# A change to a kernel

A Trainium2 kernel in raw Bass. Each change is traced through the code before it is run; then its result is given, and at the end why.

## The inputs

From the reference program:

~~~python
kernel_name = 'mk_sandwich_d1_jaxref_r8_631e5f'
~~~

The reference program's inputs, by name, type and shape:

~~~text
L0_attn_x: float32 [4, 512, 256]
L0_attn_Wq1: float32 [256, 128]
L0_attn_Wq2: float32 [128, 512]
L0_attn_Wk1: float32 [256, 128]
L0_attn_Wk2: float32 [128, 512]
L0_attn_Wv: float32 [256, 512]
L0_attn_Wo: float32 [512, 256]
L0_attn_norm_w: float32 [512]
L0_ffn_W1: float32 [6, 1024, 256]
L0_ffn_B1: float32 [6, 1024]
L0_ffn_W2: float32 [6, 256, 1024]
L0_ffn_B2: float32 [6, 256]
L0_ffn_LN_G: float32 [5, 256]
L0_ffn_LN_B: float32 [5, 256]
~~~

## The kernel

This version passes the check below. Lines that stand in the diff are not repeated here, as marked.

~~~python
import concourse.bass as bass
from concourse import mybir
from contextlib import ExitStack
NT = 4
# ... lines 5 to 19 stand in the diff
    ALU = mybir.AluOpType
    ACT = mybir.ActivationFunctionType
    ctx = ExitStack()
    with ctx:
        def sb(name, shape, dt=f32):
# ... lines 25 to 32 stand in the diff
        HF = sb("HF", [128, 3, TOK])
        HH = sb("HH", [128, HR, TOK], f32r)
        HL = sb("HL", [128, HR, TOK], f32r)
        GB = sb("GB", [128, 2, 3, 256])
        B20 = sb("B20", [128, 256])
# ... lines 38 to 45 stand in the diff
        ONE = sb("ONE", [128, 1])
        MH = sb("MH", [128, 4])
        ST = sb("ST", [128, NT, 4, 6])
        MV = sb("MV", [128, NT, 4, 2])
        VE = sb("VE", [128, NT, 4])
        RS = sb("RS", [128, NT, 4])
# ... lines 52 to 67 stand in the diff
        raw = {"q1": R[:, 3, 0, :], "k1": R[:, 3, 1, :],
               "q2": R[:, 3, 2:4, :].rearrange("p a n -> p (a n)"),
               "k2": R[:, 2, 0:2, :].rearrange("p a n -> p (a n)"),
               "v": R[:, 1, :, :].rearrange("p a n -> p (a n)"),
               "o": STG[:, 0, :]}
        size = {"q1": 256, "k1": 256, "q2": 512, "k2": 512, "v": 1024, "o": 1024}
        srcs = {"q1": wq1, "k1": wk1, "q2": wq2, "k2": wk2, "v": wv, "o": wo}
        for c in range(4):
            load(-100 + c, X[:, 0, c, :], x[0][:, c, :], (f"ldx0{c}",),
                 engine="sync" if c % 2 == 0 else "scalar")
        for i, w in enumerate(("q1", "k1", "q2", "k2", "v")):
            load(-90 + i, raw[w], srcs[w], ("ldw_" + w,), engine="scalar" if i < 3 else "sync")
        load(-95, ID[:, :], ident_in, ("ldid",))
        for t in range(1, NT):
            load(-80 + t, X[:, t, :, :], x[t], (f"ldx{t}",))
        load(-85, NW[:, :], nw, ("ldnw",))
        load(-84, raw["o"], srcs["o"], ("ldw_o",))
        load(-70, B1[:, :], b1, ("ldb1",))
        load(-69, B20[:, :], b2[0:1, :].to_broadcast([128, 256]), ("ldb2",))
        op("vector", -100, [], lambda e: e.memset(ONE[:, :], 1.0), ("one",))
        op("gpsimd", -100, [], lambda e: e.memset(MH[:, :], -0.5), ("mhalf",))
        def split(key, src, hi, lo, name, ready, hi_waits=(), lo_waits=(), lo_engine="gpsimd"):
            op("scalar", key, [*ready, *hi_waits],
# ... lines 91 to 106 stand in the diff
            return b, i, src, 1024 * i
# ... lines 108 to 116 stand in the diff
                prev = p - SR
                freed = [("wo_lo",)] if prev == 0 else [("wp_lo", prev)]
            load(key - 12 if b else -60 + i, STG[:, slot, :], src, (f"ldp{slot}", p), freed)
            if b == 0:
                free = []
            elif b == 1:
                free = [("proj", NT - 1, 3)]
            else:
                free = [("mm2", 4 * (b - 2) + 3, 7)]
            hi, lo = WH[:, b % 2, a:a + 1024], WL[:, b % 2, a:a + 1024]
            op("scalar", key, [(f"ldp{slot}", p), *free],
               lambda e, hi=hi, slot=slot: e.activation(hi, STG[:, slot, :], ACT.Copy), ("wp_hi", p))
            op("gpsimd", key + 1.5, [("wp_hi", p), (f"ldp{slot}", p), *free],
               lambda e, hi=hi, lo=lo, slot=slot: e.tensor_tensor(lo, STG[:, slot, :],
# ... lines 131 to 137 stand in the diff
        def stats(key, name, t, src, ready, gap=0.0):
            for c in range(4):
                op("vector", key + gap * c, [w for w in ready(c)],
                   lambda e, c=c: e.bn_stats(ST[:, t, c, :], src[:, c, :]), (name + "_st", t, c))
            for c in range(4):
                op("vector", key + gap * 4 + 0.01 * c, [(name + "_st", t, c)],
                   lambda e, c=c: e.bn_aggr(MV[:, t, c, :], ST[:, t, c, :]), (name + "_mv", t, c))
            op("gpsimd", key + gap * 4 + 0.5, [(name + "_mv", t, 3)],
               lambda e: e.tensor_scalar(VE[:, t, :], MV[:, t, :, 1], EPS_LN, 1.0, ALU.add, ALU.mult),
               (name + "_ve", t))
            op("gpsimd", key + gap * 4 + 0.6, [(name + "_ve", t), ("mhalf",)],
               lambda e: e.tensor_tensor(RS[:, t, :], VE[:, t, :], MH[:, :], ALU.pow),
               (name + "_rs", t))
        def norm(key, name, t, dst, src, gap=0.0, extra=()):
            for c in range(4):
                op("vector", key + gap * c, [(name + "_rs", t), *extra],
# ... lines 154 to 182 stand in the diff
                todo += [(sl, mh), (sh, ml), (sh, mh)]
            for i, (s, m) in enumerate(todo):
                r = e.matmul(dst, s, m, start=first and i == 0, stop=last and i == len(todo) - 1)
            return r
        def w_att(name, a, n):
# ... lines 188 to 352 stand in the diff
            stats(E + 1.5 * sp, name, t, R[:, t], lambda c, n=n: [("y", n, c // 2)], 1.3 * sp)
            norm(E + 9 * sp, name, t, R[:, t], R[:, t], 1.3 * sp)
            if b < NB - 1:
                for i, (nm, o) in enumerate((("mulg", ALU.mult), ("addb", ALU.add))):
                    for c in range(4):
                        wait = ([("ldg%d" % (b % 2), b, 2), (name + "_nm", t, c)] if i == 0 else [("mulg", n, c)])
# ... lines 359 to 365 stand in the diff
                                                                GB[:, b % 2, 2, :], ALU.add),
                       ("addb2", n + 4) if c == 3 else None)
            else:
                for c in range(4):
                    eng = "gpsimd" if c % 2 else "vector"
                    op(eng, E + 5 + 0.01 * c, [(name + "_nm", t, c)],
                       lambda e, t=t, c=c: e.tensor_tensor(R[:, t, c, :], R[:, t, c, :], X[:, t, c, :], ALU.add),
                       (f"fin{c % 2}", t, c))
# ... lines 374 to 381 stand in the diff
            for key, _, waits, emit, done, step in q:
                if done is None:
                    continue
                s = done[0]
                if s not in sems:
                    sems[s] = [ctx.enter_context(nc.semaphore("s_" + s)), 0]
                    owner[s] = e
# ... lines 389 to 402 stand in the diff
                        eng.wait_ge(sems[s][0], v)
                last = emit(eng)
                if done is not None:
                    last.then_inc(sems[done[0]][0], step)
        block = ctx.enter_context(nc.Block())
        @block.sync
        def _(eng):
            issue(eng, "sync")
        @block.scalar
        def _(eng):
            issue(eng, "scalar")
        @block.vector
        def _(eng):
            issue(eng, "vector")
        @block.gpsimd
        def _(eng):
            issue(eng, "gpsimd")
        @block.tensor
        def _(eng):
            issue(eng, "tensor")
def kernel(**inputs):
    import numpy as np
    import concourse.bacc as bacc
    from concourse.bass_utils import run_bass_kernel_spmd
    a = {k[3:]: np.asarray(v) for k, v in inputs.items()}
    feat = {
        "x": a["attn_x"].reshape(4, 4, 128, 256).transpose(0, 2, 1, 3),
        "wq1": a["attn_Wq1"].reshape(2, 128, 128).transpose(1, 0, 2).reshape(128, 256),
        "wk1": a["attn_Wk1"].reshape(2, 128, 128).transpose(1, 0, 2).reshape(128, 256),
        "wq2": a["attn_Wq2"],
        "wk2": a["attn_Wk2"],
        "wv": a["attn_Wv"].reshape(2, 128, 512).transpose(1, 0, 2).reshape(128, 1024),
        "wo": a["attn_Wo"].reshape(4, 128, 256).transpose(1, 0, 2).reshape(128, 1024),
        "nw": a["attn_norm_w"].reshape(4, 128).T,
        "w1": a["ffn_W1"].transpose(0, 2, 1).reshape(6, 2, 128, 1024).transpose(0, 2, 1, 3).reshape(6, 128, 2048),
        "b1": a["ffn_B1"].reshape(6, 8, 128).transpose(2, 0, 1).reshape(128, 48),
        "w2": a["ffn_W2"].transpose(0, 2, 1).reshape(6, 8, 128, 256).transpose(0, 2, 1, 3).reshape(6, 128, 2048),
        "b2": a["ffn_B2"],
        "lng": a["ffn_LN_G"],
        "lnb": a["ffn_LN_B"],
        "ident": np.eye(128, dtype=np.float32),
    }
    nc = bacc.Bacc("TRN2", target_bir_lowering=False, num_devices=1)
    arrays, args = {}, []
    for name, v in feat.items():
        v = np.ascontiguousarray(v)
        arrays[f"in_{name}"] = v
        args.append(nc.dram_tensor(f"in_{name}", v.shape, mybir.dt.from_np(v.dtype), kind="ExternalInput").ap())
    out = nc.dram_tensor("out_0", (4, 128, 4, 256), mybir.dt.float32, kind="ExternalOutput").ap()
    sandwich(nc, *args, out)
    r = run_bass_kernel_spmd(nc, [arrays], core_ids=[0])
    got = np.asarray(r.results[0]["out_0"])
    return got.transpose(0, 2, 1, 3).reshape(4, 512, 256)
~~~

## The check

Each version is built for the chip and then run in the instruction-level simulator with its race detector on. The run must end, and the outputs must be finite and agree with the reference within bounds. A version can fail by a data race, a semaphore race, a deadlock, NaN or inf, wrong values, a read of memory that it has not written, or a refusal by the build. The simulator fills memory that was never written with NaN and refuses most reads of bytes that still belong to an earlier tile.

## Change 1, to the kernel above

~~~diff
--- before.py
+++ after.py
@@ -5,15 +5,19 @@
 NB = 6
 TOK = 512
 LAG = 3
-ZR = 4
-GR = 3
-HR = 6
-SR = 3
-T_ATT = 25.0
-T_STEP = 2.62
-T_FF0 = 4 * T_ATT + 28.0
+RING = 4
+XR = 3
+HR = 4
+SR = 2
 EPS_LN = 1e-5
 EPS_RMS = 1e-6
+A_AT = [0.0, 26.0, 54.0, 94.0]
+A_LONG = [26.0, 28.0, 40.0, 40.0]
+F_AT = 58.0
+F_MIX = 5.1
+F_STEP = 2.62
+def f_key(g):
+    return F_AT + F_MIX * min(g, 16) + F_STEP * max(g - 16, 0)
 def sandwich(nc, x, wq1, wk1, wq2, wk2, wv, wo, nw, w1, b1, w2, b2, lng, lnb, ident_in, out):
     f32 = mybir.dt.float32
     f32r = mybir.dt.float32r
@@ -25,8 +29,8 @@
             return ctx.enter_context(nc.sbuf_tensor(name, shape, dt))
         X = sb("X", [128, NT, 4, 256])
         R = sb("R", [128, NT, 4, 256])
-        XH = sb("XH", [128, NT, 2, TOK], f32r)
-        XL = sb("XL", [128, NT, 2, TOK], f32r)
+        XH = sb("XH", [128, XR, 2, TOK], f32r)
+        XL = sb("XL", [128, XR, 2, TOK], f32r)
         WH = sb("WH", [128, 2, 4096], f32r)
         WL = sb("WL", [128, 2, 4096], f32r)
         STG = sb("STG", [128, SR, 1024])
@@ -38,8 +42,12 @@
         FB = sb("FB", [128, TOK])
         AB = sb("AB", [128, 2, TOK])
         KB = sb("KB", [128, 2, TOK])
-        QB = sb("QB", [128, 2, TOK])
-        SB = sb("SB", [128, 2, TOK])
+        QB = sb("QB", [128, 4, TOK])
+        SB = sb("SB", [128, 4, TOK])
+        UH = sb("UH", [128, 2, TOK], f32r)
+        UL = sb("UL", [128, 2, TOK], f32r)
+        OH = sb("OH", [128, 2, TOK], f32r)
+        OL = sb("OL", [128, 2, TOK], f32r)
         B1 = sb("B1", [128, NB * 8])
         NW = sb("NW", [128, 4])
         ID = sb("ID", [128, 128])
@@ -52,16 +60,17 @@
         MS = sb("MS", [128, NT, 4])
         RI = sb("RI", [128, NT, 4])
         BK = [ctx.enter_context(nc.psum_tensor(f"BK{i}", [128, TOK], f32)) for i in range(8)]
-        ZB = [BK[0], BK[1], BK[2], BK[3]]
-        TB = BK[4]
-        PA = [BK[5], BK[6]]
-        RB = BK[7]
-        GBK = [BK[0], BK[1], BK[2]]
-        ACC = [[BK[5], BK[6]], [BK[7], BK[3]]]
+        PA = [BK[4], BK[5]]
+        ACC = [[BK[6], BK[7]], [BK[4], BK[5]]]
         queues = {e: [] for e in ("sync", "scalar", "vector", "gpsimd", "tensor")}
         sems, place = {}, {}
+        ring_op, ring_free = [], {}
+        bank_of, slot_of, slot_prior = {}, {}, {}
         def op(engine, key, waits, emit, done=None, step=1):
             queues[engine].append((key, len(queues[engine]), waits, emit, done, step))
+        def product(key, waits, emit, done, freed):
+            ring_free[done] = freed
+            op("tensor", key, [*waits, ("ring", done)], lambda e: emit(e, bank_of[done]), done)
         def load(key, dst, src, name, waits=(), engine="sync"):
             op(engine, key, waits, lambda e: e.dma_start(dst, src), name, 16)
         AW = {"q1": 0, "k1": 256, "q2": 512, "k2": 1024, "v": 1536, "o": 2560}
@@ -91,16 +100,16 @@
                lambda e: e.activation(hi, src, ACT.Copy), (name + "_hi",))
             op(lo_engine, key + 0.5, [(name + "_hi",), *ready, *lo_waits],
                lambda e: e.tensor_tensor(lo, src, hi.bitcast(f32), ALU.subtract), (name + "_lo",))
-        for i, w in enumerate(("q1", "k1", "q2", "k2", "v")):
+        for w, key in (("q1", -60), ("k1", -59), ("q2", -12.6), ("k2", -12.4), ("v", -12.2)):
             a = AW[w]
-            split(-60 + i, raw[w], WH[:, 1, a:a + size[w]], WL[:, 1, a:a + size[w]], "w" + w,
-                  [("ldw_" + w,)], lo_engine="vector" if i < 2 else "gpsimd")
-        op("gpsimd", -40, [("ldw_o",), ("ldnw",)],
+            split(key, raw[w], WH[:, 1, a:a + size[w]], WL[:, 1, a:a + size[w]], "w" + w,
+                  [("ldw_" + w,)], lo_engine="vector" if w in ("q1", "k1") else "gpsimd")
+        op("gpsimd", -2, [("ldw_o",), ("ldnw",)],
            lambda e: e.tensor_tensor(STG[:, 0, :].rearrange("p (m n) -> p m n", m=4),
                                      STG[:, 0, :].rearrange("p (m n) -> p m n", m=4),
                                      NW[:, :].unsqueeze(2).to_broadcast([128, 4, 256]), ALU.mult),
            ("wo_scaled",))
-        split(-2, raw["o"], WH[:, 1, 2560:3584], WL[:, 1, 2560:3584], "wo", [("wo_scaled",)])
+        split(0.5, raw["o"], WH[:, 1, 2560:3584], WL[:, 1, 2560:3584], "wo", [("wo_scaled",)])
         def piece(p):
             b, i = (p - 1) // 4, (p - 1) % 4
             src = (w1 if i < 2 else w2)[b][:, (i % 2) * 1024:(i % 2) * 1024 + 1024]
@@ -108,9 +117,11 @@
         for p in range(1, 1 + 4 * NB):
             b, i, src, a = piece(p)
             if b == 0:
-                key = 22.0 + 9.0 * i
+                key = 10.0 + 10.0 * i
             else:
-                key = T_FF0 + T_STEP * 8 * (4 * (b - 1)) + 12.0 + 14.0 * i
+                key = f_key(32 * (b - 1)) + 12.0 + 14.0 * i
+                if b == 1:
+                    key = A_AT[3] + A_LONG[3] + 8.0 + 12.0 * i
             slot = p % SR
             freed = []
             if p >= SR:
@@ -131,7 +142,7 @@
                                                                   hi.bitcast(f32), ALU.subtract),
                ("wp_lo", p))
         for b in range(NB - 1):
-            key = -10.0 + b if b < 2 else T_FF0 + T_STEP * 32 * (b - 1) + 20
+            key = -10.0 + b if b < 2 else f_key(32 * (b - 1)) + 20
             free = [("addb2", 4 * (b - 2) + 7)] if b >= 2 else []
             for i, v in enumerate((lng[b:b + 1, :], lnb[b:b + 1, :], b2[b + 1:b + 2, :])):
                 load(key + 0.01 * i, GB[:, b % 2, i, :], v.to_broadcast([128, 256]), (f"ldg{b % 2}", b, i), free)
@@ -154,29 +165,25 @@
                    lambda e, c=c: e.tensor_scalar(dst[:, c, :], src[:, c, :], MV[:, t, c, 0:1],
                                                   RS[:, t, c:c + 1], ALU.subtract, ALU.mult),
                    (name + "_nm", t, c))
-        def turn(key, name, t, ready, free_x, gap=1.2):
+        def turn(key, name, t, ready, last_use, gap=1.2):
+            slots.append((key, (name, t), last_use))
             for k in range(2):
-                turns.append((key + gap * k, name, t, k))
-                def tr(e, k=k):
+                def tr(e, bank, k=k):
                     for c in range(4):
-                        m = e.transpose(TB[:, c * 128:(c + 1) * 128], R[:, t, c, k * 128:(k + 1) * 128], ID[:, :])
+                        m = e.transpose(bank[:, c * 128:(c + 1) * 128], R[:, t, c, k * 128:(k + 1) * 128], ID[:, :])
                     return m
-                op("tensor", key + gap * k, [*ready, ("ldid",), ("bank free", name, t, k)], tr, ("turn", name, t, k))
-                op("scalar", key + gap * k + 0.8, [("turn", name, t, k), *free_x],
-                   lambda e, k=k: e.activation(XH[:, t, k, :], TB[:, :], ACT.Copy), ("xhi", name, t, k))
-                op("vector", key + gap * k + 1.5, [("xhi", name, t, k), *free_x],
-                   lambda e, k=k: e.tensor_tensor(XL[:, t, k, :], TB[:, :], XH[:, t, k, :].bitcast(f32),
-                                                  ALU.subtract), ("xlo", name, t, k))
-        turns = []
-        ring, ring_last = [], {}
-        def zbank(name):
-            i = len(ring)
-            ring.append(name)
-            return ZB[i % ZR], ([READER[ring[i - ZR][0]](*ring[i - ZR][1:])] if i >= ZR else [])
-        READER = {"u": lambda t, q: ("ulo", t, q),
-                  "zk": lambda t, m: ("f", t, m),
-                  "zq": lambda t, m: ("q", t, m),
-                  "v": lambda t, m: ("kv", t, m)}
+                ev = ("turn", name, t, k)
+                product(key + gap * k, [*ready, ("ldid",)], tr, ev, ("xlo", name, t, k))
+                op("scalar", key + gap * k + 0.8, [ev, ("slot", name, t)],
+                   lambda e, k=k, ev=ev: e.activation(XH[:, slot_of[name, t], k, :], bank_of[ev][:, :], ACT.Copy),
+                   ("xhi", name, t, k))
+                op("vector", key + gap * k + 1.5, [("xhi", name, t, k), ("slot", name, t)],
+                   lambda e, k=k, ev=ev: e.tensor_tensor(XL[:, slot_of[name, t], k, :], bank_of[ev][:, :],
+                                                         XH[:, slot_of[name, t], k, :].bitcast(f32), ALU.subtract),
+                   ("xlo", name, t, k))
+        slots = []
+        def xt(name, t, k):
+            return XH[:, slot_of[name, t], k, :], XL[:, slot_of[name, t], k, :]
         def mm3(e, dst, pairs, first=True, last=True, fresh=None):
             todo = []
             for (sh, sl), (mh, ml) in pairs:
@@ -188,165 +195,158 @@
             a += AW[name]
             return WH[:, 1, a:a + n], WL[:, 1, a:a + n]
         for t in range(NT):
-            A = t * T_ATT
+            A, LONG = A_AT[t], A_LONG[t]
             x_in = (lambda c: [(f"ldx0{c}",)]) if t == 0 else (lambda c, t=t: [(f"ldx{t}",)])
             stats(A - 16, "l1", t, X[:, t], x_in, 0.5)
             raw_done = {0: [], 1: [("wv_lo",)], 2: [("wk2_lo",)], 3: [("wq1_lo",), ("wk1_lo",), ("wq2_lo",)]}[t]
             norm(A - 11, "l1", t, R[:, t], X[:, t], 0.5, raw_done)
-            turn(A - 7.5, "l1", t, [("l1_nm", t, 3)], [])
-            par = t % 2
+            turn(A - 7.5, "l1", t, [("l1_nm", t, 3)], ("v", t, 3))
             for q in range(2):
                 w = ("q1", "k1")[q]
-                bank, free = zbank(("u", t, q))
-                hu, lu = HH[:, 2 + 2 * par + q, :], HL[:, 2 + 2 * par + q, :]
-                def up(e, w=w, bank=bank, t=t):
-                    return mm3(e, bank[:, :], [(w_att(w, 128 * k, 128), (XH[:, t, k, :], XL[:, t, k, :]))
-                                               for k in range(2)])
-                op("tensor", A - 3 + q, [("xlo", "l1", t, 1), (f"w{w}_lo",), *free], up, ("u", t, q))
-                zfree = [] if t < 2 else [("zq" if q == 0 else "zk", t - 2, 3)]
-                op("scalar", A - 2 + q, [("u", t, q), *zfree],
-                   lambda e, hu=hu, bank=bank: e.activation(hu, bank[:, :], ACT.Copy), ("uhi", t, q))
-                op("vector", A - 1.4 + q, [("uhi", t, q), *zfree],
-                   lambda e, hu=hu, lu=lu, bank=bank: e.tensor_tensor(lu, bank[:, :], hu.bitcast(f32), ALU.subtract),
-                   ("ulo", t, q))
+                ev = ("u", t, q)
+                def up(e, bank, w=w, t=t):
+                    return mm3(e, bank[:, :], [(w_att(w, 128 * k, 128), xt("l1", t, k)) for k in range(2)])
+                product(A - 3 + q, [("xlo", "l1", t, 1), (f"w{w}_lo",)], up, ev, ("ulo", t, q))
+                ufree = [] if t < 1 else [("zq" if q == 0 else "zk", t - 1, 3)]
+                op("scalar", A - 2 + q, [ev, *ufree],
+                   lambda e, q=q, ev=ev: e.activation(UH[:, q, :], bank_of[ev][:, :], ACT.Copy), ("uhi", t, q))
+                op("vector", A - 1.4 + q, [("uhi", t, q), *ufree],
+                   lambda e, q=q, ev=ev: e.tensor_tensor(UL[:, q, :], bank_of[ev][:, :],
+                                                         UH[:, q, :].bitcast(f32), ALU.subtract), ("ulo", t, q))
             for m in range(4):
-                M = A + T_ATT / 4 * m
+                ev = ("zq", t, m)
+                product(A + 0.8 * m, [("ulo", t, 0), ("wq2_lo",)],
+                        lambda e, bank, m=m: mm3(e, bank[:, :], [(w_att("q2", 128 * m, 128), (UH[:, 0, :], UL[:, 0, :]))]),
+                        ev, ("zc", t, m))
+                used = [(n, t - 1, m) for n in ("osq", "ohi", "olo")] if t else []
+                op("vector", A + 0.9 + 0.8 * m, [ev, *used],
+                   lambda e, m=m, ev=ev: e.tensor_copy(QB[:, m, :], bank_of[ev][:, :]), ("zc", t, m))
+                op("scalar", A + 4.5 + 0.01 * m, [("zc", t, m)],
+                   lambda e, m=m: e.activation(QB[:, m, :], QB[:, m, :], ACT.Silu), ("q", t, m))
+            for m in range(4):
+                M = A + 2.0 + (LONG - 2) / 4 * m
                 i = 4 * t + m
                 p = i % 2
                 def before(name, d=2, i=i):
                     return [(name, (i - d) // 4, (i - d) % 4)] if i >= d else []
-                banks = {}
-                for z, (kind, w, q) in enumerate((("zk", "k2", 1), ("zq", "q2", 0), ("v", "v", None))):
-                    bank, free = zbank((kind, t, m))
-                    banks[kind] = bank
-                    if q is not None:
-                        src = (HH[:, 2 + 2 * par + q, :], HL[:, 2 + 2 * par + q, :])
-                        pairs = [(w_att(w, 128 * m, 128), src)]
-                        rdy = [("ulo", t, q)]
-                    else:
-                        pairs = [(w_att(w, 512 * k + 128 * m, 128), (XH[:, t, k, :], XL[:, t, k, :]))
-                                 for k in range(2)]
-                        rdy = []
-                    op("tensor", M + 0.8 * z, [*rdy, (f"w{w}_lo",), *free],
-                       lambda e, bank=bank, pairs=pairs: mm3(e, bank[:, :], pairs), (kind, t, m))
-                zk, zq, v = banks["zk"], banks["zq"], banks["v"]
-                ab, kb, qb, hb = AB[:, p, :], KB[:, p, :], QB[:, p, :], SB[:, p, :]
-                op("scalar", M + 1.0, [("zk", t, m), *before("k", 1)],
-                   lambda e, zk=zk: e.activation(FB[:, :], zk[:, :], ACT.Sigmoid), ("f", t, m))
-                op("scalar", M + 1.7, [("f", t, m), *before("scan")],
-                   lambda e, ab=ab: e.activation(ab, FB[:, :], ACT.Sigmoid), ("a", t, m))
-                op("scalar", M + 2.4, [("f", t, m), *before("scan")],
-                   lambda e, kb=kb: e.activation(kb, FB[:, :], ACT.Sigmoid, scale=-1.0), ("k", t, m))
-                op("scalar", M + 3.1, [("zq", t, m), *before("ohi"), *before("osq"), *before("olo")],
-                   lambda e, qb=qb, zq=zq: e.activation(qb, zq[:, :], ACT.Sigmoid), ("sq", t, m))
-                op("vector", M + 3.3, [("v", t, m), ("k", t, m)],
-                   lambda e, kb=kb, v=v: e.tensor_tensor(kb, v[:, :], kb, ALU.mult), ("kv", t, m))
-                op("vector", M + 4.0, [("sq", t, m)],
-                   lambda e, qb=qb, zq=zq: e.tensor_tensor(qb, zq[:, :], qb, ALU.mult), ("q", t, m))
-                op("vector", M + 4.8, [("kv", t, m), ("a", t, m), *before("rms")],
+                zk, v = ("zk", t, m), ("v", t, m)
+                product(M, [("ulo", t, 1), ("wk2_lo",)],
+                        lambda e, bank, m=m: mm3(e, bank[:, :], [(w_att("k2", 128 * m, 128), (UH[:, 1, :], UL[:, 1, :]))]),
+                        zk, ("t1", t, m))
+                product(M + 1.0, [("xlo", "l1", t, 1), ("wv_lo",)],
+                        lambda e, bank, m=m, t=t: mm3(e, bank[:, :], [(w_att("v", 512 * k + 128 * m, 128), xt("l1", t, k))
+                                                                      for k in range(2)]),
+                        v, ("kv", t, m))
+                ab, kb, qb, hb = AB[:, p, :], KB[:, p, :], QB[:, m, :], SB[:, m, :]
+                op("scalar", M + 1.0, [zk, *before("t2", 1)],
+                   lambda e, zk=zk: e.activation(FB[:, :], bank_of[zk][:, :], ACT.Tanh, scale=0.5), ("t1", t, m))
+                op("vector", M + 1.5, [("t1", t, m)],
+                   lambda e: e.tensor_scalar(FB[:, :], FB[:, :], 0.25, 0.25, ALU.mult, ALU.add), ("f4", t, m))
+                op("scalar", M + 1.7, [("f4", t, m), *before("scan")],
+                   lambda e, kb=kb: e.activation(kb, FB[:, :], ACT.Tanh), ("t2", t, m))
+                op("gpsimd", M + 2.4, [("t2", t, m), *before("scan")],
+                   lambda e, ab=ab, kb=kb: e.tensor_scalar(ab, kb, 0.5, 0.5, ALU.mult, ALU.add), ("a", t, m))
+                op("vector", M + 3.3, [v, ("a", t, m)],
+                   lambda e, kb=kb, v=v: e.scalar_tensor_tensor(kb, kb, -1.0, bank_of[v][:, :], ALU.add, ALU.mult),
+                   ("kv", t, m))
+                op("vector", M + 4.8, [("kv", t, m), ("a", t, m)] + ([("rms", t - 1)] if t else []),
                    lambda e, ab=ab, kb=kb, hb=hb: e.tensor_tensor_scan(hb, ab, kb, 0.0, ALU.mult, ALU.add),
                    ("scan", t, m))
-                op("gpsimd", M + 6.4, [("scan", t, m), ("q", t, m)],
+                op("gpsimd", M + 6.0, [("scan", t, m), ("q", t, m)],
                    lambda e, qb=qb, hb=hb: e.tensor_tensor(qb, qb, hb, ALU.mult), ("o", t, m))
+                op("scalar", M + 7.4, [("o", t, m), *before("proj")],
+                   lambda e, qb=qb, p=p: e.activation(OH[:, p, :], qb, ACT.Copy), ("ohi", t, m))
                 op("scalar", M + 8.0, [("o", t, m)],
                    lambda e, qb=qb, hb=hb: e.activation(hb, qb, ACT.Square), ("osq", t, m))
-                op("scalar", M + 8.6, [("o", t, m), *before("proj")],
-                   lambda e, qb=qb, p=p: e.activation(HH[:, p, :], qb, ACT.Copy), ("ohi", t, m))
-                op("vector", M + 9.3, [("o", t, m), ("ohi", t, m), *before("proj")],
-                   lambda e, qb=qb, p=p: e.tensor_tensor(HL[:, p, :], qb, HH[:, p, :].bitcast(f32), ALU.subtract),
+                op("vector", M + 8.1, [("o", t, m), ("ohi", t, m), *before("proj")],
+                   lambda e, qb=qb, p=p: e.tensor_tensor(OL[:, p, :], qb, OH[:, p, :].bitcast(f32), ALU.subtract),
                    ("olo", t, m))
-                def rms(e, hb=hb, m=m):
-                    for c in range(4):
-                        r = e.matmul(RB[:, c:c + 1], hb[:, c * 128:(c + 1) * 128], ONE[:, :],
-                                     start=(m == 0 and c == 0), stop=(m == 3), skip_group_check=True)
-                    return r
-                op("tensor", M + 9.8, [("osq", t, m), ("one",)] + ([("ms", t - 1)] if m == 0 and t else []),
-                   rms, ("rms", t, m))
                 def proj(e, p=p, m=m):
                     wh, wl = w_att("o", 256 * m, 256)
                     for c in range(4):
-                        oh, ol = (h[:, p, c * 128:(c + 1) * 128] for h in (HH, HL))
+                        oh, ol = (h[:, p, c * 128:(c + 1) * 128] for h in (OH, OL))
                         dst = PA[c // 2][:, (c % 2) * 256:(c % 2) * 256 + 256]
                         for i, (s, w) in enumerate(((ol, wh), (oh, wl), (oh, wh))):
                             r = e.matmul(dst, s, w, start=(m == 0 and c % 2 == 0 and i == 0),
                                          stop=(m == 3 and i == 2), skip_group_check=True)
                     return r
-                op("tensor", M + 10.3, [("olo", t, m), ("ohi", t, m), ("wo_lo",)]
+                op("tensor", M + 8.8, [("olo", t, m), ("ohi", t, m), ("wo_lo",)]
                    + ([("pev", t - 1, 3)] if m == 0 and t else []), proj, ("proj", t, m))
-            Z = A + T_ATT * 0.75 + 12.5
-            op("vector", Z, [("rms", t, 3)],
-               lambda e, t=t: e.tensor_scalar(MS[:, t, :], RB[:, 0:4], 1.0 / 512, EPS_RMS, ALU.mult, ALU.add),
-               ("ms", t))
-            op("gpsimd", Z + 0.2, [("ms", t), ("mhalf",)],
+            def rms(e, bank):
+                for m in range(4):
+                    for c in range(4):
+                        r = e.matmul(bank[:, c:c + 1], SB[:, m, c * 128:(c + 1) * 128], ONE[:, :],
+                                     start=(m == 0 and c == 0), stop=(m == 3), skip_group_check=True)
+                return r
+            Z = M + 8.9
+            product(Z, [("osq", t, 3), ("one",)], rms, ("rms", t), ("ms", t))
+            op("vector", Z + 0.3, [("rms", t)],
+               lambda e, t=t: e.tensor_scalar(MS[:, t, :], bank_of["rms", t][:, 0:4], 0.25 / 512, EPS_RMS,
+                                              ALU.mult, ALU.add), ("ms", t))
+            op("gpsimd", Z + 0.5, [("ms", t), ("mhalf",)],
                lambda e, t=t: e.tensor_tensor(RI[:, t, :], MS[:, t, :], MH[:, :], ALU.pow), ("ri", t))
             for c in range(4):
-                op("vector", Z + 1 + 0.4 * c, [("ri", t), ("proj", t, 3), ("turn", "l1", t, 1)],
+                op("vector", Z + 1.6 + 0.3 * c, [("ri", t), ("proj", t, 3), ("turn", "l1", t, 1)],
                    lambda e, t=t, c=c: e.tensor_scalar(R[:, t, c, :], PA[c // 2][:, (c % 2) * 256:(c % 2) * 256 + 256],
-                                                       RI[:, t, c:c + 1], None, ALU.mult), ("pev", t, c))
+                                                       RI[:, t, c:c + 1], -0.5, ALU.mult, ALU.mult), ("pev", t, c))
             stats(Z + 3, "l2", t, R[:, t], lambda c, t=t: [("pev", t, c)], 0.4)
             norm(Z + 6.5, "l2", t, R[:, t], R[:, t], 0.3)
             op("gpsimd", Z + 8, [("l2_nm", t, 3)],
                lambda e, t=t: e.tensor_tensor(X[:, t, :, :], X[:, t, :, :], R[:, t, :, :], ALU.add), ("x1", t))
-            stats(Z + 11, "l3", t, X[:, t], lambda c, t=t: [("x1", t)], 0.4)
-            norm(Z + 14, "l3", t, R[:, t], X[:, t], 0.3)
-            turn(Z + 15.5, "l3", t, [("l3_nm", t, 3)], [("v", t, 3)])
+            stats(Z + 10.5, "l3", t, X[:, t], lambda c, t=t: [("x1", t)], 0.4)
+            norm(Z + 13.5, "l3", t, R[:, t], X[:, t], 0.3)
+            turn(Z + 15, "l3", t, [("l3_nm", t, 3)], ("mm1", t, 7))
             for c in range(4):
                 op("gpsimd", Z + 17.5 + 0.01 * c, [("turn", "l3", t, 1)],
                    lambda e, t=t, c=c: e.tensor_tensor(R[:, t, c, :], R[:, t, c, :], B20[:, :], ALU.add),
                    ("addb2", t) if c == 3 else None)
-        last_q = ("q", NT - 1, 3)
         for n in range(4 * NB):
             b, t = n // 4, n % 4
-            S = T_FF0 + 8 * T_STEP * n
             src = "l3" if b == 0 else f"f{b - 1}"
+            acc = 0 if n < 2 else (n + 1) % 2
             for j in range(8):
-                K = S + T_STEP * j
                 g = 8 * n + j
+                K = f_key(g)
                 def at(name, d, g=g):
                     return [(name, (g - d) // 8, (g - d) % 8)] if g >= d else []
-                bank = GBK[g % GR]
-                free = at("ghi", GR)
-                if g < GR:
-                    free = [("f", NT - 1, 3), ("q", NT - 1, 3), ("kv", NT - 1, 3)]
-                def mm1(e, bank=bank, b=b, t=t, j=j):
+                ev = ("mm1", n, j)
+                def mm1(e, bank, b=b, t=t, j=j, src=src):
                     return mm3(e, bank[:, :], [((WH[:, b % 2, 1024 * k + 128 * j:1024 * k + 128 * j + 128],
                                                  WL[:, b % 2, 1024 * k + 128 * j:1024 * k + 128 * j + 128]),
-                                                (XH[:, t, k, :], XL[:, t, k, :])) for k in range(2)])
-                op("tensor", K, [("xlo", src, t, 1), ("wp_lo", 2 + 4 * b), *free], mm1, ("mm1", n, j))
+                                                xt(src, t, k)) for k in range(2)])
+                product(K, [("xlo", src, t, 1), ("wp_lo", 2 + 4 * b)], mm1, ev, ("ghi", n, j))
                 hf, hs = g % 3, g % HR
                 bias = B1[:, 8 * b + j:8 * b + j + 1]
-                att = [("proj", NT - 1, 3)] if g < HR else []
                 op("scalar", K + 1.5, [("mm1", n, j), *at("hlo", 3), ("ldb1",)],
-                   lambda e, bank=bank, hf=hf, bias=bias: e.activation(HF[:, hf, :], bank[:, :], ACT.Gelu, bias=bias),
+                   lambda e, ev=ev, hf=hf, bias=bias: e.activation(HF[:, hf, :], bank_of[ev][:, :], ACT.Gelu, bias=bias),
                    ("gf", n, j))
-                op("scalar", K + 2.2, [("mm1", n, j), *at("mm2", HR), *att],
-                   lambda e, bank=bank, hs=hs, bias=bias: e.activation(HH[:, hs, :], bank[:, :], ACT.Gelu, bias=bias),
+                op("scalar", K + 2.2, [("mm1", n, j), *at("mm2", HR)],
+                   lambda e, ev=ev, hs=hs, bias=bias: e.activation(HH[:, hs, :], bank_of[ev][:, :], ACT.Gelu, bias=bias),
                    ("ghi", n, j))
-                op("vector", K + 2.9, [("gf", n, j), ("ghi", n, j), *at("mm2", HR), *att],
+                op("vector", K + 2.9, [("gf", n, j), ("ghi", n, j), *at("mm2", HR)],
                    lambda e, hf=hf, hs=hs: e.tensor_tensor(HL[:, hs, :], HF[:, hf, :], HH[:, hs, :].bitcast(f32),
                                                            ALU.subtract), ("hlo", n, j))
-                def mm2(e, b=b, n=n, j=j, hs=hs):
+                def mm2(e, b=b, n=n, j=j, hs=hs, acc=acc):
                     a = 2048 + 256 * j
                     wh, wl = WH[:, b % 2, a:a + 256], WL[:, b % 2, a:a + 256]
                     for c in range(4):
                         oh, ol = (h[:, hs, c * 128:(c + 1) * 128] for h in (HH, HL))
-                        dst = ACC[n % 2][c // 2][:, (c % 2) * 256:(c % 2) * 256 + 256]
+                        dst = ACC[acc][c // 2][:, (c % 2) * 256:(c % 2) * 256 + 256]
                         for i, (s, w) in enumerate(((ol, wh), (oh, wl), (oh, wh))):
                             r = e.matmul(dst, s, w, start=(j == 0 and c % 2 == 0 and i == 0),
                                          stop=(j == 7 and i == 2), skip_group_check=True)
                     return r
                 free = []
                 if j == 0:
-                    free = ([("y", n - 2, 1)] if n >= 2 else
-                            [("pev", NT - 1, 3)] if n == 0 else
-                            [("ms", NT - 1), ("kv", NT - 1, 3), ("q", NT - 1, 3), ("f", NT - 1, 3)])
-                op("tensor", K + T_STEP * LAG + 1.3, [("hlo", n, j), ("ghi", n, j), ("wp_lo", 4 + 4 * b), *free],
+                    free = ([] if n == 0 else [("y", 0, 1)] if n == 1 else
+                            [("pev", NT - 1, 3)] if n == 2 else [("y", 1, 1)] if n == 3 else [("y", n - 2, 1)])
+                op("tensor", f_key(g + LAG) + 1.3, [("hlo", n, j), ("ghi", n, j), ("wp_lo", 4 + 4 * b), *free],
                    mm2, ("mm2", n, j))
-            E = S + T_STEP * (7 + LAG) + 3.0
+            E = f_key(8 * n + 7 + LAG) + 3.0
             for h in range(2):
                 op("vector", E + 0.7 * h, [("mm2", n, 7), ("addb2", n)],
-                   lambda e, n=n, t=t, h=h: e.tensor_tensor(
-                       R[:, t, 2 * h:2 * h + 2, :].rearrange("p a n -> p (a n)"), ACC[n % 2][h][:, :],
+                   lambda e, n=n, t=t, h=h, acc=acc: e.tensor_tensor(
+                       R[:, t, 2 * h:2 * h + 2, :].rearrange("p a n -> p (a n)"), ACC[acc][h][:, :],
                        R[:, t, 2 * h:2 * h + 2, :].rearrange("p a n -> p (a n)"), ALU.add), ("y", n, h))
             name = f"f{b}"
             sp = 1.0 if b < NB - 1 else 0.3
@@ -359,7 +359,7 @@
                         op("gpsimd", E + 14 + 3 * i + 0.5 * c, wait,
                            lambda e, t=t, c=c, b=b, i=i, o=o: e.tensor_tensor(R[:, t, c, :], R[:, t, c, :],
                                                                               GB[:, b % 2, i, :], o), (nm, n, c))
-                turn(E + 20, name, t, [("addb", n, 3)], [("mm1", n, 7)], 2.6)
+                turn(E + 20, name, t, [("addb", n, 3)], ("mm1", n + 4, 7), 2.6)
                 for c in range(4):
                     op("gpsimd", E + 24 + 0.5 * c, [("turn", name, t, 1)],
                        lambda e, t=t, c=c, b=b: e.tensor_tensor(R[:, t, c, :], R[:, t, c, :],
@@ -374,8 +374,6 @@
                     op("sync", E + 6 + 0.01 * c, [(f"fin{c % 2}", t, c)],
                        lambda e, t=t, c=c: e.dma_start(out[t][:, c, :], R[:, t, c, :]), ("stored", t, c), 16)
         op("sync", 1e9, [("stored", NT - 1, 3)], lambda e: None)
-        in_order = sorted(turns)
-        prior = {("bank free", *b[1:]): ("xlo", *a[1:]) for a, b in zip(in_order, in_order[1:])}
         order = {e: sorted(q, key=lambda o: (o[0], o[1])) for e, q in queues.items()}
         owner = {}
         for e, q in order.items():
@@ -389,14 +387,29 @@
                 assert owner[s] == e, s
                 sems[s][1] += step
                 place[done] = sems[s][1]
+        for _, _, waits, _, done, _ in order["tensor"]:
+            if done in ring_free:
+                bank_of[done] = BK[len(ring_op) % RING]
+                ring_op.append(done)
+        ring_prior = {d: ring_free[ring_op[i - RING]] for i, d in enumerate(ring_op) if i >= RING}
+        slots.sort()
+        for i, (_, who, last_use) in enumerate(slots):
+            slot_of[who] = i % XR
+            if i >= XR:
+                slot_prior[who] = slots[i - XR][2]
+        def resolve(w):
+            if w[0] == "ring":
+                return ring_prior.get(w[1])
+            if w[0] == "slot":
+                return slot_prior.get(w[1:])
+            return w
         def issue(eng, name):
             seen = {}
             for key, _, waits, emit, done, step in order[name]:
                 for w in waits:
-                    if w[0] == "bank free":
-                        if w not in prior:
-                            continue
-                        w = prior[w]
+                    w = resolve(w)
+                    if w is None:
+                        continue
                     s, v = w[0], place[w]
                     if seen.get(s, 0) < v:
                         seen[s] = v
~~~

### Trace

1. The hunks, in order.
- Constants: `RING = 4`, `XR = 3`, `HR = 4`, `SR = 2`, `A_AT`, `A_LONG`, `f_key`.
- Buffers: XH and XL get 3 slots, QB and SB get 4, and UH, UL, OH, OL are new.
- PSUM: ring BK[0..3], PA = BK[4], BK[5], ACC = [BK6, BK7] and [BK4, BK5].
- `product` defers bank choice and its free event through `("ring", done)`.
- Splits and piece keys move; `turn` takes `last_use` and fills `slots`.
- The attention body is rewritten: tanh for sigmoid, a single `rms` product.
- The FFN uses `f_key`, `acc` and ring banks; `turn` gives `("mm1", n + 4, 7)`.
- The end builds `bank_of`, `slot_of`, `slot_prior` and `resolve`.

2. Space. In bytes per partition: X and R 32768, XH and XL 24576, WH and WL 65536, STG 8192, HF 6144, HH and HL 16384, GB 6144, B20 1024, FB 2048, AB and KB 8192, QB and SB 16384, UH to OL 16384. These sum to 203776. ID, B1, ST and the other small ones add about 1500, giving about 205300. The Trainium skill's SBUF page puts the usable amount near 208 KiB, which is 212992, so it fits. PSUM stays at 8 banks.

3. STG with two slots. Does piece 2 overwrite the raw `wo` in slot 0? Its load has prev = 0 and waits `("wo_lo",)`, and `wo_lo` itself follows `wo_hi`. Piece 3 waits `wp_lo` 1. Piece 1 goes to slot 1, which holds no raw weight. Closed.

4. Operands. `scalar_tensor_tensor(kb, kb, -1.0, bank_of[v]...)` is a vector instruction with one PSUM tensor input, which the PSUM page allows. The gpsimd `tensor_scalar(ab, kb, ...)` touches SBUF only. The values agree too: sigmoid(z) = 0.5 + 0.5 tanh(z/2), f4 = f/2, t2 = tanh(f/2), a = 0.5 + 0.5 t2. Then kb = (t2 - 1)v = -2kv, so the output is scaled by -2; `0.25 / 512` and `-0.5` undo that.

5. Ring frees. A bank is reusable after `xlo`, `ulo`, `zc`, `t1`, `kv`, `ms` or `ghi`. `turn` is read by `xhi`, then by `xlo`, which waits on it. `mm1` is read by `gf` and `ghi` on ScalarE, whose queue the skill calls strict FIFO, with `ghi` second. Each product's last reader is therefore named.

6. ACC. n = 0 and n = 1 use BK6/BK7, and n = 1 waits `("y", 0, 1)`. n = 2 moves to BK4/BK5 after `("pev", 3, 3)`. n = 3 waits `("y", 1, 1)`, and n = 4 waits `("y", 2, 1)`. These match the previous user of each pair.

7. XH slots: sort the keys. l1 turns sit at `A - 7.5`: -7.5, 18.5, 46.5, 86.5. For l3, Z = M + 8.9 with M = A + 2 + 0.75(LONG - 2): M = 20, 47.5, 84.5, 124.5; Z = 28.9, 56.4, 93.4, 133.4; keys Z + 15 = 43.9, 71.4, 108.4, 148.4. For f0, E = f_key(8n + 10) + 3: n = 0 gives 58 + 51 + 3 = 112, key 132; n = 1 gives 167.8; n = 2 gives 188.8.
Sorted by index: 0 l1,0; 1 l1,1; 2 l3,0; 3 l1,2; 4 l3,1; 5 l1,3; 6 l3,2; 7 f0,0; 8 l3,3; 9 f0,1; 10 f0,2.

8. Prior uses through `slots[i - XR][2]`. Index 3 waits `("v", 0, 3)`: tensor key 20 + 1 = 21, before 46.5, fine. Index 4 waits `("v", 1, 3)` at 48.5, fine. Index 5, (l1, 3), takes slot 2 from (l3, 0) and waits `("mm1", 0, 7)`. Its key is f_key(7) = 58 + 35.7 = 93.7. The turn itself is at 86.5. Does anything on the tensor queue between them need that turn's copies?

9. Follow it. `xhi` for (l1, 3) carries `("slot", name, t)`, which `resolve` turns into `("mm1", 0, 7)`; `place` gives 8, the eighth `mm1` increment. `xlo` waits on `xhi`. On the tensor queue, `product(A - 3 + q, [("xlo", "l1", t, 1), ...` for t = 3 has key 94 - 3 = 91. The queue is sorted by key, so `u(3, 0)` at 91 stands ahead of `mm1(0, 7)` at 93.7. `mm1(0, 6)` is at 88.6, so at that point `mm1` has counted only 7.

10. Can the tensor engine pass that wait? `issue` emits `eng.wait_ge` in stream order before the product, so later instructions stay behind it; the reorder the skill describes only pulls LDWEIGHTS ahead of matmuls, not a matmul past an unmet wait. The chain is `u(3,0)` → `xlo(l1,3,1)` → `xhi(l1,3,1)` → `mm1` = 8 → an instruction behind `u(3,0)`. No other engine increments `mm1`, as `assert owner[s] == e` confirms. The cycle is closed and independent of timing.

11. A second place. Index 10, (f0, 2), waits on index 7, (f0, 0), whose last use is `mm1(4, 7)` at f_key(39) = 199.9. Its turns are at 188.8 and 191.4. The ring order there is mm1 g = 34, turn 0, g = 35, turn 1, g = 36, g = 37, so g = 37 needs `xlo(f0,2,0)` while that needs g = 39. This is another cycle, caused by f0,0 sorting ahead of l3,3. In the steady state a turn lies near position 8n + 18.8 and waits g = 8n + 15, which is harmless.

12. Do earlier items fail before that? `mm1(0, 0..6)` need `l3,0`, whose slot 2 is fresh, and pieces 1 and 2, whose hi copies at keys 10 and 20 come earlier on ScalarE. SB reuse is held by `("rms", t - 1)`, and UH reuse by `zq`/`zk` of t - 1. Nothing printed gives a race or a NaN ahead of the stop.

13. Weighing. Buffers and arithmetic hold up. The three-slot XH ring makes the fourth l1 turn wait for a matmul queued behind `u(3, 0)`, which consumes that turn. This is certain on every schedule, since it follows from queue order. The forecast is that the run stops with tensor, scalar and vector waiting on one another.

Verdict before the run: it deadlocks (chance of passing: 3 in 100).

### Result

The version deadlocked.

~~~text
DeadlockException: Deadlock detected!
simulate(): machine quiescent with 9 timeline(s) still parked — deadlock:
  Core 0: ACT waits for PE, PE waits for DVE, DVE waits for ACT.
  Core 0: ACT is stuck at I-386 (Activation, kernel.py:178): s_mm1 (Sem220) is 7 and must be >= 8. PE I-4899 (Matmult, kernel.py:192) would add 1, but comes 47 instructions after I-4849, where PE is stuck; 184 more instructions would add to it.
  Core 0: PE is stuck at I-4849 (EventSemaphore, just before kernel.py:192): s_xlo (Sem144) is 10 and must be >= 12. DVE I-1902 (TensorTensor, kernel.py:181) would add 1, but comes 1 instruction after I-1901, where DVE is stuck; 45 more instructions would add to it.
  Core 0: DVE is stuck at I-1901 (EventSemaphore, just before kernel.py:181): s_xhi (Sem127) is 10 and must be >= 11. ACT I-386 (Activation, kernel.py:178) would add 1, but ACT is stuck at it; 45 more instructions would add to it.
  Core 0: SP is stuck at I-82 (DMACopy, kernel.py:75): s_wp_lo (Sem190) is 4 and must be >= 5. PL I-3680 (TensorTensor, kernel.py:141) would add 1, but comes 44 instructions after I-3604, where PL is stuck; 19 more instructions would add to it.
  Core 0: PL is stuck at I-3604 (EventSemaphore, just before kernel.py:256): s_scan (Sem149) is 11 and must be >= 12. DVE I-1906 (TensorScalarPtr, kernel.py:253) would add 1, but comes 3 instru
~~~

## Trying a fix

Steps 9 and 10 found it: ACT's `s_mm1` at 7, needing 8, is the slot wait of `("l1", 3)`; PE's `s_xlo` at 10, needing 12, is `u(3, 0)`. Rotation `i % XR` picks the wrong slot. Reusing the earliest-released slot cures this and step 11's cycle, keeping `XR = 3`.

~~~diff
--- before.py
+++ after.py
@@ -394,8 +394,12 @@
         ring_prior = {d: ring_free[ring_op[i - RING]] for i, d in enumerate(ring_op) if i >= RING}
         slots.sort()
-        for i, (_, who, last_use) in enumerate(slots):
-            slot_of[who] = i % XR
-            if i >= XR:
-                slot_prior[who] = slots[i - XR][2]
+        pos = {o[4]: i for i, o in enumerate(order["tensor"])}
+        tail = [None] * XR
+        for _, who, last_use in slots:
+            i = min(range(XR), key=lambda s: -1 if tail[s] is None else pos[tail[s]])
+            slot_of[who] = i
+            if tail[i] is not None:
+                slot_prior[who] = tail[i]
+            tail[i] = last_use
         def resolve(w):
             if w[0] == "ring":
~~~

`("l1", 3)` at 86.5 now follows `v(2, 3)` at 85.5, and `("f0", 2)` at 188.8 follows `mm1(3, 7)` at 178.9. Later turns also find a last use ahead of them: `("f0", 3)` at 209.8 follows 199.9. No buffer grows. The recounted bank frees also point backwards in the keys. What remains is a race or a wrong value after the old stop, which the deadlock could have hidden; that risk looks modest. Chance of passing: 84 in 100.

The patched version passed the check.

The run confirms that the program ends with correct values and no reported race, so the feared hidden fault did not show; the patched version was not run on a chip. The patch cures the fault at its source and keeps `XR = 3` and the other buffer sizes. It gives up the plain rotation: `("l1", 3)` now inherits the slot of `("l1", 2)`, with its last use only 1.0 in key before the turn.

## Why change 1 failed

The rule is in the code: `wait_ge` stands in an in-order queue, so a slot's previous last use must stand on PE ahead of every product that needs the new tenant's copies. `slots[i - XR][2]` names that last use by rotation and never compares its place in the queue.

The kernel before the change gave each `t` its own slot, `XH[:, t, k, :]`, so no turn waited for another `t`'s last use of an XH slot. A chip would hang too (not run).

The trace in hindsight. The forecast was right, and by the true cause. Steps 7 to 10 decided it: the sorted slot list, the wait of l1,3 and the queue order on PE.

Step 11's second cycle also stands on recount: g = 37 takes the bank of the first f0,2 turn, four products earlier, whose copy waits for g = 39. The run stopped before it, so that cycle was never seen in a run. The patched version lacks it, since there f0,2 waits for `("mm1", 3, 7)`. Step 2's fit is consistent with the run starting.

To carry over. When slots are shared out by sorted key across interleaved streams, list the slots by hand and check that each inherited last use stands, on its in-order queue, ahead of every instruction that needs the new tenant.
